# Retimed schedule tables: output-projection weight loads and the start of the partial projection in the last head group, plus the window layout of even tiles

A Trainium2 kernel in Tile, reviewed for correctness before it was run.

## The reference

~~~python
import numpy as np
import jax
import jax.numpy as jnp
def _softmax(x, axis=-1):
    return jax.nn.softmax(x, axis=axis)
def _gelu(x):
    return jax.nn.gelu(x, approximate=True)
def _silu(x):
    return jax.nn.silu(x)
def _sigmoid(x):
    return jax.nn.sigmoid(x)
def _layernorm(x, axis=-1, eps=1e-05):
    m = jnp.mean(x, axis=axis, keepdims=True)
    v = jnp.var(x, axis=axis, keepdims=True)
    return (x - m) / jnp.sqrt(v + eps)
def _scatter_add(tgt, idx, src, axis=0):
    return tgt.at[idx].add(src)
def _segment_sum(src, seg, n):
    return jax.ops.segment_sum(src, seg, n)
kernel_name = 'mk_xattn_ffn_d1_seqx_r4_2a1544'
def setup_inputs(seed: int=0):
    np.random.seed(seed)
    _w = jnp.asarray
    def _rec_inputs():
        import jax
        import jax.numpy as jnp
        _rk = jax.random.key(seed)
        x = 7.22e-05 + 1 * jax.random.normal(jax.random.fold_in(_rk, 1), (16, 100, 512), jnp.float32)
        _lenS = 100 - jax.random.randint(jax.random.fold_in(_rk, 7), (16,), 0, max(1, 100 // 4) + 1, jnp.int32)
        _lenS2 = 361 - jax.random.randint(jax.random.fold_in(_rk, 8), (16,), 0, max(1, 361 // 4) + 1, jnp.int32)
        _ctx_2048P = jax.random.normal(jax.random.fold_in(_rk, 11), (16, 16, 512), jnp.float32)
        _ctx_2048c = jax.random.dirichlet(jax.random.fold_in(_rk, 511), 0.3 * jnp.ones((16,), jnp.float32), (16, 361))
        _ctx_2048t = jnp.einsum('bsk,bkd->bsd', _ctx_2048c, _ctx_2048P)
        _ctx_2048t = _ctx_2048t * jax.lax.rsqrt(jnp.mean(jnp.square(_ctx_2048t)) + 1e-12) * 0.953939
        ctx_2048 = -0.000514642 + 1.00011 * (_ctx_2048t + 0.3 * jax.random.normal(jax.random.fold_in(_rk, 611), (16, 361, 512), jnp.float32))
        return (x, ctx_2048)
    x, ctx_2048 = _rec_inputs()
    def _L0_xattn_setup():
        import jax, jax.numpy as jnp
        import numpy as np
        D_MODEL = 512
        NUM_HEADS = 16
        HEAD_DIM = D_MODEL // NUM_HEADS
        def _fq_sym(x, axis):
            s = jnp.max(jnp.abs(x), axis=axis, keepdims=True) / 127.0
            s = jnp.maximum(s, 1e-08)
            q = jnp.clip(jnp.round(x / s), -127.0, 127.0) * s
            return x + jax.lax.stop_gradient(q - x)
        def _fq_unsigned(x, axis):
            s = jnp.max(x, axis=axis, keepdims=True) / 255.0
            s = jnp.maximum(s, 1e-08)
            q = jnp.clip(jnp.round(x / s), 0.0, 255.0) * s
            return x + jax.lax.stop_gradient(q - x)
        key = jax.random.key(seed)
        ks = jax.random.split(key, 8)
        B, N, M, C = (2, 512, 128, D_MODEL)
        return {'x': jax.random.normal(ks[0], (B, N, C), jnp.float32), 'cond': jax.random.normal(ks[1], (B, M, C), jnp.float32), 'Wq': jax.random.normal(ks[2], (C, C), jnp.float32) * 0.02, 'bq': jnp.zeros((C,), jnp.float32), 'Wkv': jax.random.normal(ks[3], (C, 2 * C), jnp.float32) * 0.02, 'bkv': jnp.zeros((2 * C,), jnp.float32), 'Wp': jax.random.normal(ks[4], (C, C), jnp.float32) * 0.02, 'bp': jnp.zeros((C,), jnp.float32)}
    _L0_xattn_all = _L0_xattn_setup()
    _L0_xattn_in = {k: v for k, v in _L0_xattn_all.items() if k in ('Wq', 'bq', 'Wkv', 'bkv', 'Wp', 'bp')}
    del _L0_xattn_all
    def _L0_ffn_setup():
        import jax, jax.numpy as jnp
        import numpy as np
        NORM_EPS = 1e-05
        def _quant_input(x):
            s = 127.0 / jnp.clip(jnp.max(jnp.abs(x), axis=-1, keepdims=True), 1e-05, None)
            return jnp.clip(jnp.round(x * s), -128.0, 127.0) / s
        def _rmsnorm(x, w, eps):
            return x * jax.lax.rsqrt(jnp.mean(x * x, axis=-1, keepdims=True) + eps) * w
        key = jax.random.key(seed)
        k0, k1, k2 = jax.random.split(key, 3)
        dim, hidden = (512, 1408)
        x = jax.random.normal(k0, (4, 512, dim), dtype=jnp.float32)
        w13 = jax.random.normal(k1, (2 * hidden, dim), dtype=jnp.float32) * 0.02
        w2 = jax.random.normal(k2, (dim, hidden), dtype=jnp.float32) * 0.02
        norm_w = jnp.ones((hidden,), dtype=jnp.float32)
        return {'x': x, 'w13': w13, 'w2': w2, 'norm_w': norm_w}
    _L0_ffn_all = _L0_ffn_setup()
    _L0_ffn_in = {k: v for k, v in _L0_ffn_all.items() if k in ('w13', 'w2', 'norm_w')}
    del _L0_ffn_all
    return {'x': x, 'ctx_2048': ctx_2048, 'L0_xattn_Wq': _L0_xattn_in['Wq'], 'L0_xattn_bq': _L0_xattn_in['bq'], 'L0_xattn_Wkv': _L0_xattn_in['Wkv'], 'L0_xattn_bkv': _L0_xattn_in['bkv'], 'L0_xattn_Wp': _L0_xattn_in['Wp'], 'L0_xattn_bp': _L0_xattn_in['bp'], 'L0_ffn_w13': _L0_ffn_in['w13'], 'L0_ffn_w2': _L0_ffn_in['w2'], 'L0_ffn_norm_w': _L0_ffn_in['norm_w']}
def reference(x, ctx_2048, L0_xattn_Wq, L0_xattn_bq, L0_xattn_Wkv, L0_xattn_bkv, L0_xattn_Wp, L0_xattn_bp, L0_ffn_w13, L0_ffn_w2, L0_ffn_norm_w):
    import jax
    import jax.numpy as jnp
    def _L0_xattn_ref(x, cond, Wq, bq, Wkv, bkv, Wp, bp):
        import jax, jax.numpy as jnp
        import numpy as np
        D_MODEL = 512
        NUM_HEADS = 16
        HEAD_DIM = D_MODEL // NUM_HEADS
        def _fq_sym(x, axis):
            s = jnp.max(jnp.abs(x), axis=axis, keepdims=True) / 127.0
            s = jnp.maximum(s, 1e-08)
            q = jnp.clip(jnp.round(x / s), -127.0, 127.0) * s
            return x + jax.lax.stop_gradient(q - x)
        def _fq_unsigned(x, axis):
            s = jnp.max(x, axis=axis, keepdims=True) / 255.0
            s = jnp.maximum(s, 1e-08)
            q = jnp.clip(jnp.round(x / s), 0.0, 255.0) * s
            return x + jax.lax.stop_gradient(q - x)
        B, N, C = x.shape
        H, hd = (NUM_HEADS, HEAD_DIM)
        q = (x @ Wq + bq).reshape(1, B * N, H, hd)
        kv = (cond @ Wkv + bkv).reshape(1, -1, 2, H, hd)
        k, v = (kv[:, :, 0], kv[:, :, 1])
        scale = 1.0 / np.sqrt(hd).astype(np.float32)
        q = jnp.transpose(q * scale, (0, 2, 1, 3))
        k = jnp.transpose(k, (0, 2, 1, 3))
        v = jnp.transpose(v, (0, 2, 1, 3))
        q = _fq_sym(q, axis=-1)
        k = _fq_sym(k, axis=-1)
        v = _fq_sym(v, axis=2)
        attn = jnp.einsum('bhqd,bhkd->bhqk', q, k)
        attn = jax.nn.softmax(attn.astype(jnp.float32), axis=-1)
        attn = _fq_unsigned(attn, axis=-1)
        out = jnp.einsum('bhqk,bhkd->bhqd', attn, v)
        out = jnp.transpose(out, (0, 2, 1, 3)).reshape(B, N, C)
        return out @ Wp + bp
    def _L0_ffn_ref(x, w13, w2, norm_w):
        import jax, jax.numpy as jnp
        import numpy as np
        NORM_EPS = 1e-05
        def _quant_input(x):
            s = 127.0 / jnp.clip(jnp.max(jnp.abs(x), axis=-1, keepdims=True), 1e-05, None)
            return jnp.clip(jnp.round(x * s), -128.0, 127.0) / s
        def _rmsnorm(x, w, eps):
            return x * jax.lax.rsqrt(jnp.mean(x * x, axis=-1, keepdims=True) + eps) * w
        xq = _quant_input(x)
        x13 = jnp.einsum('bsd,fd->bsf', xq, w13)
        x1, x3 = jnp.split(x13, 2, axis=-1)
        gated = jnp.square(jax.nn.relu(x1)) * x3
        inner = _rmsnorm(gated, norm_w, NORM_EPS)
        iq = _quant_input(inner)
        out = jnp.einsum('bsh,dh->bsd', iq, w2)
        return out
    x = x + _L0_xattn_ref(_layernorm(x, axis=-1), ctx_2048, L0_xattn_Wq, L0_xattn_bq, L0_xattn_Wkv, L0_xattn_bkv, L0_xattn_Wp, L0_xattn_bp)
    x = x + _L0_ffn_ref(_layernorm(x, axis=-1), L0_ffn_w13, L0_ffn_w2, L0_ffn_norm_w)
    return x
_drawn_inputs = setup_inputs
def setup_inputs(seed=0):
    import zlib
    import numpy as np
    out = dict(_drawn_inputs(seed))
    spreads = {'L0_xattn_bq': (0.0, 2.0),
     'L0_xattn_bkv': (0.0, 0.1),
     'L0_xattn_bp': (0.0, 0.1),
     'L0_ffn_norm_w': (1.0, 0.2)}
    factors = {'L0_xattn_Wq': 3.69}
    for name, (base, spread) in spreads.items():
        noise = np.random.default_rng([zlib.crc32(name.encode()), seed]).standard_normal(out[name].shape)
        drawn = base * np.exp(spread * noise) if base else spread * noise
        out[name] = jnp.asarray(drawn.astype(out[name].dtype))
    for name, factor in factors.items():
        out[name] = (out[name] * factor).astype(out[name].dtype)
    return out
~~~

## The kernel before

This version passed the check below.

Parts that the change does not touch are left out, as marked.

~~~python
import math
from contextlib import ExitStack
import concourse.bass as bass
import concourse.tile as tile
from concourse import mybir
from concourse.masks import make_identity
from concourse._compat import with_exitstack
F32 = mybir.dt.float32
F32R = mybir.dt.float32r
F16 = mybir.dt.float16
BF16 = mybir.dt.bfloat16
I8 = mybir.dt.int8
U8 = mybir.dt.uint8
U16 = mybir.dt.uint16
AF = mybir.ActivationFunctionType
ALU = mybir.AluOpType
AX = mybir.AxisListType
PSUM = bass.MemoryType.PSUM
DRAM = bass.MemoryType.DRAM
P = 128
C = 512
H = 16
HD = 32
NQ = 1600
NK = 5776
KB = 126
NB = 46
NKP = NB * KB
NP = 22
NT = 13
G = 4
HID = 1408
NF = 11
NR = (NB - NP) // 2
LN255 = math.log(255.0)
MAGIC = 12582912.0
TWO_1024 = float(2**73 + 25 * 2**60)
LAG = 4
WHEN = {
    "context": -5.0, "high": -2.3, "low": -2.0, "max": 0.4, "keep": 0.7, "scale": 1.0, "inverse": 1.35,
    "round": 1.8, "values": 1.5, "split": 1.9, "turn": 8.8, "first": 7.8, "every": 2.7, "load": -7.1,
    "stats": -5.0, "root": -3.6, "invert": -2.6, "apply": -1.4, "move": 0.15, "project": 2.2, "codes": 2.6, "store": 3.4,
}
MAXIMA = ((23, 0, 0, 24, 32), (35, 1, 24, 36, 64), (41, 2, 36, 42, 128))
CODES = (
    (1, 0, 4, 0, 128), (1, 4, 23, 0, 32), (1, 23, 46, 0, 32), (2, 4, 8, 32, 128), (3, 8, 24, 32, 64), (5, 24, 40, 32, 64),
)
PLAN = {
    "keys": (
        ((-4, 0), (2, 4), (4, 6), (6, 8), (8, 10), (10, 12)),
        ((12, 14), (14, 16), (16, 18), (18, 20), (20, 22), (22, 24)),
        ((24, 26), (26, 28), (28, 30), (30, 32), (32, 34), (34, 36)),
        ((36, 38), (38, 40), (40, 42), (42, 44), (44, 46), (48, 49)),
    ),
    "query": ((0, 4, 5), (14, 14, 18), (25, 27, 29), (39, 41, 43)),
    "copy": ((8, 10, 11), (19, 21, 23), (31, 33, 35), (50, 50, 51)),
    "max": (
        *((31 + i, 0, 0, 30, 16 * i, 16 * i + 16) for i in range(8)),
        (39, 1, 30, 38, 0, 64), (40, 1, 30, 38, 64, P), (44, 2, 38, 44, 0, 64), (45, 2, 38, 44, 64, P), (46, 3, 44, NB),
    ),
    "finish": (47, 48),
    "divide": (
        (49, 0, 23, 0, HD), (49, 23, NB, 0, HD), (50, 0, 4, HD, P), (51, 4, 8, HD, P), (51, 8, 24, HD, 2 * HD),
        (53, 24, 40, HD, 2 * HD), (55, 40, NB, HD, 2 * HD), (57, 8, 16, 2 * HD, P), (59, 16, 24, 2 * HD, P),
        (61, 24, 32, 2 * HD, P), (63, 32, 40, 2 * HD, P), (65, 40, NB, 2 * HD, P),
    ),
    "end": (
        (49, 0, 23, 0, HD), (49, 23, NB, 0, HD), (50, 0, 4, HD, P), (51, 4, 16, HD, P), (52, 16, 28, HD, P),
        (53, 28, 38, HD, P), (53, 38, NB, HD, P),
    ),
    "prefetch": (46, 47, 47, 48),
    "store": (2, 5, 8, 8),
    "warm": (4, 2, 4, 4),
}
LAST = {
    "keys": (
        ((-4, 0), (4, 5), (6, 7), (8, 9), (10, 11), (11, 12)),
        tuple((n, n + 1) for n in range(12, 24, 2)),
        tuple((n, n + 1) for n in range(24, 36, 2)),
    ),
    "query": ((0, 4, 5), (14, 14, 18), (25, 27, 29)),
    "copy": ((8, 9, 10), (19, 21, 22), (31, 33, 34)),
    "warm": (4, 4, 4, 4, 4, 4, 4),
    "weights": (4, 5, 7, 7, 9),
    "load": (-1, 1),
    "project": (2, 2, 2, 2, 3, 3, 3, 3),
    "busy": (4, 0, 0),
    "add": 3,
    "store": 4,
    "piece": (36, 37, 38, 39, 40, 41, 42, 43),
    "ahead": (45, 46, 47, 47, 48, 48, 49, 49),
    "end": (4, 4, 4, 4, 3),
    "windows": (
        (("unit", 16), ("turn", 8), ("unit", "unit", 8), ("unit", 8), (6,)),
        ((13,), ("turn", "unit", 8), ("unit", 3), ("unit", "unit", 14), (8,)),
    ),
}
WINDOWS = (
    (("turn", 6, "unit"), ("unit", 3), ("unit", 20), ("unit", 7), (10,)),
    (("unit", 3), ("turn", "unit", 8), ("unit", 3), ("unit", 20), (12,)),
)
FIRST = 3
PAIRED = range(4, NT - 1)
START = (
    ("values", 4), ("norm", 0), ("codes", 0), ("project", 1), ("keep", 0), ("norm", 1), ("values", 3), ("codes", 1),
    ("scale", 0), ("up", 0, 0), ("relu", 0, 0), ("keep", 1), ("scale", 1), ("values", 2), ("gate", 0, 0),
    ("up", 1, 0), ("relu", 1, 0), ("values", 1), ("open",), ("load", 2), ("turn", 2), ("part", 8), ("part", 9),
    ("busy", 3), ("part", 10), ("gate", 1, 0), ("part", 11), ("part", 12), ("part", 13), ("part", 14),
    ("part", 15), ("project", 2), ("up", 0, 1), ("relu", 0, 1), ("part", 16), ("gate", 0, 1), ("up", 1, 1),
    ("part", 17), ("part", 18), ("part", 19), ("relu", 1, 1), ("norm", 2), ("part", 20), ("part", 21),
    ("part", 22), ("gate", 1, 1), ("part", 23), ("up", 0, 2), ("relu", 0, 2), ("part", 24), ("up", 1, 2),
    ("relu", 1, 2), ("codes", 2), ("gate", 0, 2), ("keep", 2), ("gate", 1, 2), ("up", 2, 0), ("part", 25),
    ("part", 26), ("quant", 0), ("part", 27), ("scale", 2), ("part", 28), ("part", 29), ("part", 30),
    ("spread", 0, 0), ("relu", 2, 0), ("part", 31), ("part", 32), ("spread", 0, 1), ("gather",),
    ("gate", 2, 0), ("part", 33), ("part", 34), ("quant", 1), ("up", 2, 1), ("turn", 3), ("load", 3),
    ("relu", 2, 1), ("down", 0), ("project", 3), ("out", 0), ("spread", 1, 0), ("up", 2, 2), ("relu", 2, 2),
    ("norm", 3), ("spread", 1, 1), ("codes", 3), ("gate", 2, 1), ("turn", 4), ("down", 1), ("keep", 3),
    ("scale", 3), ("load", 4), ("gate", 2, 2),
)
EACH = (
    ("quant", -1), ("project", 1), ("out", -2), ("up", 0, 0), ("load", 2), ("relu", 0, 0), ("norm", 1), ("up", 0, 1),
    ("relu", 0, 1), ("gate", 0, 0), ("spread", -1, 0), ("spread", -1, 1), ("codes", 1), ("up", 0, 2), ("turn", 2),
    ("down", -1), ("relu", 0, 2), ("gate", 0, 1), ("scale", 1), ("keep", 1), ("gate", 0, 2),
)
CHUNKS = ((1536, 1024, 1536, 1024, 656), (1024, 1536, 1024, 1536, 656))
@with_exitstack
def xattn_ffn(ctx: ExitStack, tc: tile.TileContext, xin, ctxt, wq, bq, wkv, bkv, wp, bp, w13, w2, nw, out):
    nc = tc.nc
    qscale = 1.0 / math.sqrt(HD)
    dram = ctx.enter_context(tc.tile_pool(name="dram", bufs=1, space=DRAM))
    const = ctx.enter_context(tc.tile_pool(name="const", bufs=1))
    o_dram = dram.tile([NQ, 3 * P], F32, name="o_dram")
    x1_dram = dram.tile([NQ, C], F32, name="x1_dram")
    q_dram = dram.tile([C, NT * P], BF16, name="q_dram")
    b_dram = dram.tile([H // G, 2, 2 * P], F32, name="b_dram")
    ident_f = const.tile([P, P], F32, name="ident_f")
    make_identity(nc, ident_f)
    ident_b = const.tile([P, P], BF16, name="ident_b")
    nc.vector.tensor_copy(ident_b, ident_f)
    ones_f = const.tile([P, P], F32, name="ones_f")
    nc.vector.memset(ones_f, 1.0)
    ones_m = const.tile([P, P], F32R, name="ones_m")
    ones_l = const.tile([P, P], F32R, name="ones_l")
    with tc.tile_pool(name="mask", bufs=1) as mask:
        mrow = mask.tile([P, P], F32, name="mrow")
        nc.vector.tensor_copy(ones_m, ones_f)
        nc.vector.memset(mrow[:, 0:2], 0.0)
        nc.vector.tensor_copy(ones_m[:, 0:2], mrow[:, 0:2])
        nc.vector.tensor_copy(ones_l, ones_m.bitcast(F32))
        nc.vector.memset(mrow[:, 2:], 0.0)
        nc.vector.tensor_copy(ones_l[:, P - (NKP - NK) :], mrow[:, P - (NKP - NK) :])
    pick = const.tile([P, NB - NP - 1], F16, name="pick")
    nc.vector.memset(pick, 0.0)
    nc.vector.memset(pick[:, NR - 1 : NR], -1.0)
    eps_t = const.tile([P, 1], F32, name="eps_t")
    nc.vector.memset(eps_t, 1e-5)
    def bias_parts(f, dst, p0=0):
        m0, m1 = (ident_f[p0 : p0 + 2, p0 + i : p0 + i + 1] for i in (0, 1))
        nc.vector.tensor_copy(dst, f)
        nc.vector.tensor_tensor(f, f, dst.bitcast(F32), ALU.subtract)
        nc.vector.tensor_scalar(f, f, m1, None, ALU.mult)
        nc.vector.scalar_tensor_tensor(dst, dst.bitcast(F32), m0, f, ALU.mult, ALU.add)
    def split(raw, hi, lo, eng):
        nc.scalar.copy(hi, raw)
        eng.tensor_tensor(lo, raw, hi.bitcast(F32), ALU.subtract)
    sv_all = const.tile([P, 4], F32, name="sv_all")
    og = const.tile([P, NT, 2 * HD], F32, name="og")
    ends = ctx.enter_context(tc.tile_pool(name="ends", bufs=1, side="right"))
    kb1 = ends.tile([P, NB * P // 2], F32, name="kb1")
    gen = ctx.enter_context(ExitStack())
    genp = gen.enter_context(tc.tile_pool(name="genp", bufs=1, side="right"))
    kb0 = genp.tile([P, NB * P // 2], F32, name="kb0")
    vraw = genp.tile([P, NB + 4, P + 2], F32, name="vraw")[:, :, 0:P]
    kints = [b.bitcast(BF16).rearrange("p (t c) -> p t c", c=P) for b in (kb0, kb1)]
    early = ctx.enter_context(tc.tile_pool(name="early", bufs=1))
    window = early.ring(38656)
    v8 = window.tile([P, NB, P], I8, name="v8")
    stack = [window.tile([P, 8, 3 * HD], BF16, name=f"stack{i}") for i in range(2)]
    qTs, kTs = [], []
    for i in range(2):
        qTs.append(window.tile([3 * HD, NQ], BF16, name=f"qT{i}"))
        kTs.append(window.tile([3 * HD, NKP], BF16, name=f"kT{i}"))
    att = ctx.enter_context(ExitStack())
    main = att.enter_context(tc.tile_pool(name="main", bufs=1))
    bkv_r = main.tile([P, 2 * P], F32R, name="bkv_r")
    qs = main.tile([P, NT, H], F32, name="qs")
    nqs = main.tile([P, NT, H], F32, name="nqs")
    qsp = main.tile([P, H // 2], F32, name="qsp")
    nqsp = main.tile([P, H // 2], F32, name="nqsp")
    usum = main.tile([P, 2, 50], F32, name="usum")
    ring = att.enter_context(tc.tile_pool(name="ring", bufs=2))
    codes = [main.tile([P, NB - NP, P], F16, name=f"codes{i}") for i in range(2)]
    pairc = [main.tile([P, NP * P // 2], U16, name=f"pairc{i}") for i in range(2)]
# ... lines 194 to 204 left out
    def load(g, t):
        if g < H // G and t < NB:
            cbs[g, t] = genp.tile([P, 4, P], F32, name=f"cb_{g}_{t}", tag="cb", bufs=3)
            (nc.sync if live else nc.scalar).dma_start(cbs[g, t], ctxt[:, t])
    def prefetch(g, i):
        if i < 4:
            if i == 0:
                wts_g[g] = genp.tile([P, 4, 2 * P], F32, name=f"wkv_{g}", tag="wkv", bufs=1)
# ... lines 213 to 217 left out
    def unit_pe(g, t, kb):
        if t == 0 and kb == 0:
            kint[g] = kints[g % 2]
            ks[g] = ring.tile([P, NB, G], F32, name=f"ks_{g}", tag="ks")
        if kb == 0 and t % 2 == 0:
            batch["pp", g, t // 2] = psa.tile([P, 2, 2 * P], F32, name=f"pp_{g}_{t}", tag="pp")
# ... lines 224 to 233 left out
    def pair_max(g, u):
        batch["am", g, u] = ring.tile([P, 2, G], F32, name=f"am_{g}_{u}", tag="am", bufs=3)
# ... lines 236 to 253 left out
    def keys_inverse(g, u):
        batch["rs", g, u] = ring.tile([P, 2, G], F32, name=f"rs_{g}_{u}", tag="rs", bufs=3)
# ... lines 256 to 268 left out
    tops = genp.tile([P, 4, P], F32, name="tops")
# ... lines 270 to 273 left out
    def values_turn(g, n, pool, tag="tr"):
        fin["pt"] = pool.tile([P, n, P], F32, name=f"vmt_{g}", tag=tag)
        for i in range(n):
            nc.tensor.transpose(fin["pt"][:, i, :], tops[:, i, :], ident_f)
    def values_scale(g):
        vmx = genp.tile([P, 1], F32, name=f"vmx_{g}", tag="vmx", bufs=1)
        nc.vector.reduce_max(vmx, fin["pt"].rearrange("p n c -> p (n c)"), axis=AX.X)
        nc.vector.tensor_scalar(sv_all[:, g : g + 1], vmx, 1.0 / 127.0, 1e-8, ALU.mult, ALU.max)
        fin["rsv"] = genp.tile([P, 1], F32, name=f"rsv_{g}", tag="rsv", bufs=1)
# ... lines 283 to 285 left out
    def values_spread(g, pool, tag="tr"):
        fin["pb"] = pool.tile([P, P], F32, name=f"rsvb_{g}", tag=tag)
# ... lines 288 to 302 left out
    def keys_split(h, c0, parts=(0, 1, 2)):
        g, hh = divmod(h, G)
        n = span(h, c0)
        if 0 in parts:
# ... lines 307 to 309 left out
            exp_["kd", h, c0] = ring.tile([P, 8, HD], F32, name=f"kd_{h}_{c0}", tag="kd", bufs=1)
# ... lines 311 to 322 left out
    def keys_turn(h, c0, pool):
        n = span(h, c0)
        st = exp_.pop(("st", h, c0))
        pt = exp_["pt", h, c0] = pool.tile([3 * HD, 8, P], BF16, name=f"kt_{h}_{c0}", tag="tr")
# ... lines 327 to 337 left out
    def values_copy(h, i):
        hh = h % G
        if i == 0:
            v16[h] = ring.tile([P, NB, HD], F16, name=f"v16_{h}", tag="v16")
        b0, b1 = (0, NB // 2) if i == 0 else (NB // 2, NB)
        nc.gpsimd.tensor_copy(v16[h][:, b0:b1, :], v8[:, b0:b1, hh * HD : (hh + 1) * HD])
    def values_sum(h, pool):
        ps = exp_["vs", h] = pool.tile([NR, 2 * HD], F32, name=f"vs_{h}", tag="tr")
# ... lines 346 to 353 left out
    def values_sum_keep(h, eng=nc.sync):
        ps = exp_.pop(("vs", h))
        exp_["s32", h] = ring.tile([NR, 2 * HD], F32, name=f"s32_{h}", tag="s32", bufs=1)
        exp_["row0", h] = ring.tile([NR, 2 * HD], F16, name=f"row0_{h}", tag="row0", bufs=1)
# ... lines 358 to 360 left out
    def values_rest(h):
        r = exp_["row1", h] = ring.tile([NR, 2 * HD], F16, name=f"row1_{h}", tag="row1", bufs=1)
# ... lines 363 to 365 left out
    CH = (480, 480, 448)
# ... lines 367 to 396 left out
    with (
        tc.tile_pool(name="pro", bufs=2) as pro,
        tc.tile_pool(name="pps", bufs=1, space=PSUM) as pps,
        tc.manual_schedule(),
    ):
        wkh = pro.tile([P, 4, 2 * P], F32R, name="wkh", bufs=1)
        wkl = pro.tile([P, 4, 2 * P], F32R, name="wkl", bufs=1)
        wqh = pro.tile([P, 4, C], F32R, name="wqh", bufs=1)
        wql = pro.tile([P, 4, C], F32R, name="wql", bufs=1)
        bkv_f = pro.tile([P, 2 * P], F32, name="bkv_f", bufs=1)
        bkv_p = pro.tile([P, 2 * P], F32R, name="bkv_p", bufs=1)
        bq_r = pro.tile([P, C], F32R, name="bq_r", bufs=1)
        ones_r = pro.tile([P, P], F32R, name="ones_r", bufs=1)
# ... lines 410 to 420 left out
        def staged(name, src, rows=P):
            raw = parts[name] = pro.tile([P, C], F32, name=name, tag="raw", bufs=6)
# ... lines 423 to 426 left out
        def context_high(t):
            raw = parts[f"cr_{t}"].rearrange("p (k c) -> p k c", c=P)
            parts["h", t] = pro.tile([P, 4, P], F32R, name=f"ch_{t}", tag="ch", bufs=3)
            nc.scalar.copy(parts["h", t], raw)
        def context_low(t):
            raw = parts.pop(f"cr_{t}").rearrange("p (k c) -> p k c", c=P)
            lo = parts["l", t] = pro.tile([P, 4, P], F32R, name=f"cl_{t}", tag="cl", bufs=3)
            (nc.vector if t % 3 else nc.gpsimd).tensor_tensor(lo, raw, parts["h", t].bitcast(F32), ALU.subtract)
        def first_unit(t):
            hi, lo = parts.pop(("h", t)), parts.pop(("l", t))
            if t % 2 == 0:
                batch["pp", 0, t // 2] = pps.tile([P, 2, 2 * P], F32, name=f"pp_0_{t}", tag="pp", bufs=4)
# ... lines 439 to 443 left out
        def norm_load(t):
            xn = pairs["xn", t] = pro.tile([P, C], F32, name=f"xn_{t}", tag="xn", bufs=3)
# ... lines 446 to 450 left out
        def norm_stats(t):
            st = pro.tile([P, 6], F32, name=f"st_{t}", tag="st")
            mv = pairs["mv", t] = pro.tile([P, 2], F32, name=f"mv_{t}", tag="mv")
            nc.vector.bn_stats(st, pairs["xn", t])
            nc.vector.bn_aggr(mv, st)
        def norm_root(t):
            sd = pairs["sd", t] = pro.tile([P, 1], F32, name=f"sd_{t}", tag="sd")
# ... lines 458 to 465 left out
        def query_transpose(t):
            pt = pps.tile([P, 4, P], F32, name=f"xnt_{t}", tag="xnt")
# ... lines 468 to 471 left out
        def query_move(t):
            pt = pairs.pop(("xT", t))
            xh = pairs["xh", t] = pro.tile([P, 4, P], F32R, name=f"xh_{t}", tag="xh")
            xl = pairs["xl", t] = pro.tile([P, 4, P], F32R, name=f"xl_{t}", tag="xl")
            nc.scalar.copy(xh, pt)
            nc.vector.tensor_tensor(xl, pt, xh.bitcast(F32), ALU.subtract)
        def query_project(t):
            xh, xl = pairs.pop(("xh", t)), pairs.pop(("xl", t))
            pq = pairs["pq", t] = pps.tile([P, C], F32, name=f"pq_{t}", tag="pq", bufs=2)
# ... lines 481 to 484 left out
        def query_codes(t):
            pq = pairs.pop(("pq", t)).rearrange("p (h d) -> p h d", d=HD)
            am = pro.tile([P, H], F32, name=f"qam_{t}", tag="qam")
            nc.vector.tensor_reduce(am, pq, AX.X, ALU.max, apply_absolute_value=True)
            nc.vector.tensor_scalar(qs[:, t, :], am, 1.0 / 127.0, 1e-8 / qscale, ALU.mult, ALU.max)
            rq = pro.tile([P, H], F32, name=f"rq_{t}", tag="rq", bufs=1)
            nc.vector.reciprocal(rq, qs[:, t, :])
            qi = pairs["qi", t] = pro.tile([P, C], I8, name=f"qi_{t}", tag="qi", bufs=1)
# ... lines 493 to 502 left out
        def query_store(t):
            q16 = pro.tile([P, C], BF16, name=f"q16_{t}", tag="q16", bufs=1)
            nc.scalar.copy(q16, pairs.pop(("qi", t)))
            q16T = pro.tile([P, 4, P], BF16, name=f"q16T_{t}", tag="q16T")
# ... lines 507 to 518 left out
        ks[0] = ring.tile([P, NB, G], F32, name="ks_0", tag="ks")
# ... lines 520 to 538 left out
        for t in range(NB):
# ... lines 540 to 550 left out
            if t % 8 == 7 or t in (43, NB - 1):
# ... lines 552 to 554 left out
                if t < 40:
                    at(t + WHEN["turn"] - (2.5 if t == 39 else 0), keys_turn, 0, c0, pps)
                    at(t + WHEN["turn"] - (2.5 if t == 39 else 0), keys_keep, 0, c0)
        for t, i, t0, t1, n in MAXIMA:
            for c0 in range(0, P, n):
# ... lines 560 to 564 left out
        for t in range(NT):
            n = WHEN["first"] + WHEN["every"] * t
            for name, fn in (
                ("load", norm_load),
# ... lines 569 to 578 left out
            at(n, query_transpose, t)
        n = WHEN["first"] + WHEN["every"] * 7 + WHEN["store"] + 4
        at(n, query_load, 0, 0, 8 * P)
        at(WHEN["first"] + WHEN["every"] * (NT - 1) + WHEN["codes"] + 0.5, query_scales)
        at(NB, bias_load, 1)
        for i in range(4):
# ... lines 585 to 588 left out
    late = att.enter_context(tc.tile_pool(name="late", bufs=1, reuse_waits="tile"))
    score = [late.tile([P, NKP], F32, name=f"score{i}") for i in range(2)]
    for s in score:
        nc.gpsimd.memset(s[:, NK:], -1e30)
    small = att.enter_context(tc.tile_pool(name="small", bufs=4))
    psa = ctx.enter_context(tc.tile_pool(name="psa", bufs=1, space=PSUM, reuse_waits="tile"))
    scores_ps = att.enter_context(ExitStack())
    sps = scores_ps.enter_context(tc.tile_pool(name="sps", bufs=1, space=PSUM, reuse_waits="tile"))
    with tc.manual_schedule():
# ... lines 598 to 601 left out
        NTI = len(tiles)
        plan = [
            {"pool": [], "turn": [], "pe": [], "dve": [], "act0": [], "act": [], "late": [], **{f"w{c}": [] for c in range(5)}}
            for _ in range(NTI + 8)
        ]
        def put(n, where, fn, *args, first=False):
            plan[n][where].insert(0 if first else len(plan[n][where]), lambda: fn(*args))
        def plan_keys(h, n, turn, c0):
            if turn > n + 1:
                put(n, "pool", keys_split, h, c0, (0, 1))
                put(n + 1, "pool", keys_split, h, c0, (2,))
            else:
                put(n, "pool", keys_split, h, c0)
            put(turn, "turn", keys_turn, h, c0, psa)
            put(turn, "act0", keys_keep, h, c0)
        def plan_values(h, n0, n1, n2):
            put(n0, "pool", values_copy, h, 0)
            put(n1, "pool", values_copy, h, 1)
            put(n2, "turn", values_sum, h, psa)
            put(n2, "act0", values_sum_keep, h)
            put(n2 + 1, "pool", values_rest, h, first=True)
            put(n2 + 1, "act", values_rest_keep, h)
        def plan_codes(g, n, *args):
            put(n, "pool", values_divide, g, *args)
            put(n, "act", values_round, g, *args)
        def plan_pair(g, u, n):
            for t in (0, 1):
                for kb in range(4):
                    put(n + t, "pe", unit_pe, g, 2 * u + t, kb)
                put(n + t, "act", load, g, 2 * u + t + 3)
            put(n + 1, "dve", pair_max, g, u)
            put(n + 1, "act", pair_keep, g, u, first=True)
            put(n + 2, "pool", keys_scale, g, u)
            put(n + 2, "dve", keys_inverse, g, u)
            put(n + 3, "pool", keys_round, g, u)
        def open_last():
            gen.close()
            pool = ctx.enter_context(tc.tile_pool(name="last", bufs=1, side="right", reuse_waits="tile"))
            last["bp"] = pool.tile([1, C], F32, name="bp_s")
            nc.scalar.dma_start(last["bp"], bp)
            last["wp"] = pool.tile([P, 4, C], F32, name="wp_s")
            last["x"] = pool.tile([P, C], F32, name="x_s")
            last["o"] = pool.tile([P, 3 * P], F32, name="o_s")
            last["oT"] = pool.tile([P, 3, P], F32, name="oT_s")
            last["og"] = pool.tile([P, NT, 2 * HD], F32, name="og7")
            last_w[0] = [pool.tile([P, 8, CH[0]], F32R, name=f"w13{p}_0") for p in "hl"]
        def weight_load(kb):
            nc.scalar.dma_start(last["wp"][:, kb, :], wp[:, kb, :])
        def weight_scale(kb):
            w = last["wp"][:, kb, :]
            nc.gpsimd.tensor_scalar(w, w, sv_all[:, kb : kb + 1], None, ALU.mult)
# ... lines 653 to 655 left out
        def part_turn(j):
            r = height[j]
            pt = last["pt"] = psa.tile([P, 4, P], F32, name=f"pot_{j}", tag="pp")
# ... lines 659 to 663 left out
        def part_project(j, i, kb):
            r = height[j]
            if i == 0 and kb == 0:
                last["po"] = psa.tile([P, C], F32, name=f"ppo_{j}", tag="pp")
# ... lines 668 to 676 left out
        def keep_busy(first, tag="pp"):
            if first:
                batch["busy"] = psa.tile([P, 2 * P], F32, name="busy", tag=tag)
            nc.tensor.matmul(batch["busy"], ident_f, last["wp"][:, 3, 0 : 2 * P], start=True, stop=True)
        def warm_up(n):
            busy = psa.tile([P, C], F32, name="warm", tag="oacc")
            for _ in range(n):
                nc.tensor.matmul(busy, ident_b[0 : 3 * HD, :], kT[0][:, 0:C], start=True, stop=True)
        def keep_warm(h):
            busy = psa.tile([P, C], F32, name="warm", tag="pp")
            for _ in range(2):
                nc.tensor.matmul(busy, ident_b[0 : 3 * HD, :], kT[h][:, 0:C], start=True, stop=True)
        T = {}
        tail_ps = []
        def open_tail():
            T["nw"] = window.tile([P, HID], F32, name="nw_b")
            T["x1s"] = [window.tile([P, C], F32, name=f"x1_{i}") for i in range(4)]
            T["hTs"] = [window.tile([P, 4, P], F32R, name=f"hT_{i}") for i in range(3)]
            T["xn"] = window.tile([P, C], F32, name="xn2")
            T["rl"] = [window.tile([P, CH[0]], F32, name=f"rl_{i}") for i in range(2)]
            T["inv1"] = window.tile([P, NT], F32, name="inv1")
            T["tiny"] = window.tile([P, 2, 24], F32, name="tiny")
            T["rw"] = [window.tile([P, CH[0]], F32, name=f"rw_{i}") for i in range(2)]
            T["gq"] = window.tile([P, HID], BF16, name="gq")
            T["gT"] = window.tile([P, NF, P], F32R, name="gT")
# ... lines 702 to 708 left out
        def turn_ps(name, dtype, shape):
            T["turn"] = T.get("turn", 0) + 1
            if tail_ps and T["turn"] % 2:
                return tail_ps[0].tile(shape, dtype, name=name, tag="t4")
            return psa.tile(shape, dtype, name=name, tag="tr")
# ... lines 714 to 733 left out
        def a_project(t):
            r = height[t]
            po = T["po", t] = psa.tile([P, C], F32, name=f"po_{t}", tag="pp")
# ... lines 737 to 772 left out
        def b_up(t, c):
# ... lines 774 to 776 left out
            p1 = tail_ps[0].tile([P, 512], F32, name=f"p1_{t}_{c}", tag="p1", bufs=2)
            p3 = tail_ps[0].tile([P, 512], F32, name=f"p3_{t}_{c}", tag="p3", bufs=2)
# ... lines 779 to 820 left out
            nc.vector.tensor_scalar(inv2, inv2, 1.0 / 127.0, None, ALU.mult)
            nc.vector.reciprocal(s1, inv2)
            nc.vector.tensor_tensor(s1, s1, rr, ALU.mult)
            for f0, f1 in ((0, 768), (768, HID)):
                nc.vector.tensor_scalar(g[:r, f0:f1], g[:r, f0:f1], s1, MAGIC, ALU.mult, ALU.add)
                nc.vector.tensor_scalar(gq[:r, f0:f1], g[:r, f0:f1], MAGIC, None, ALU.subtract)
        def b_turn(t, i):
            r = height[t]
            gq, gT = T["gq"], T["gT"]
            f0 = 8 * i
            n = min(8, NF - f0)
            pg = turn_ps(f"pg_{t}_{f0}", BF16, [P, n, P])
            for i in range(n):
                nc.tensor.transpose(pg[:, i, :r], gq[:r, (f0 + i) * P : (f0 + i + 1) * P], ident_b[:r, :r])
            nc.scalar.copy(gT[:, f0 : f0 + n, :r], pg[:, :n, :r])
        def b_down(t):
            r = height[t]
            gT = T["gT"]
            py = T["py", t] = psa.tile([P, C], F32, name=f"py_{t}", tag="oacc")
            for f in range(NF):
                for p in (0, 1):
                    nc.tensor.matmul(
                        py[:r], gT[:, f, :r], last_w[3][p][:, f, :], start=(f == 0 and p == 0), stop=(f == NF - 1 and p == 1)
                    )
        def b_out(t):
            r = height[t]
            py, x1 = T.pop(("py", t)), T.pop(("x1", t))
            nc.vector.scalar_tensor_tensor(x1[:r], py[:r], tiny(t, r, 19), x1[:r], ALU.mult, ALU.add)
            nc.sync.dma_start(out[t * P : t * P + r, :], x1[:r])
        for g in range(H // G):
            base = g * 50
            h = g * G
            own = LAST if g + 1 == H // G else PLAN
            for hx, starts in zip(range(h + 1, min(h + 5, H)), own["keys"]):
                for i, (n, turn) in enumerate(starts):
                    if base + n >= 0:
                        plan_keys(hx, base + n, base + turn, 8 * i)
            if g == 0:
                put(2, "act", query_load, h, 8 * P, NQ)
                for c, *fn in (
                    (0, warm_up, 5), (1, keys_turn, 0, 40, psa), (1, keys_keep, 0, 40), (1, values_max, 0, 3, 42, NB),
                    (2, values_turn, 0, 4, psa, "oacc"), (2, values_scale, 0), (2, values_diag, 0),
                    (2, keys_turn, 0, 44, psa), (2, keys_keep, 0, 44),
                    (4, values_spread, 0, psa, "oacc"), (4, values_keep, 0),
                ):
                    put(0, f"w{c}", *fn)
                for n in range(1, LAG):
                    for c in range(5):
                        put(n, f"w{c}", warm_up, 3 if c in (1, 3) else 1)
                put(2, "w3", values_sum, 0, psa)
                put(2, "w3", values_sum_keep, 0, nc.scalar)
                put(2, "w4", values_rest, 0)
                put(3, "act0", values_rest_keep, 0, nc.scalar)
                for n, *args in (*CODES, *((n - 50, *args) for n, *args in PLAN["divide"] if n > 53)):
                    put(n, "pool", values_divide, 0, *args)
                    put(n, "act0" if args[0] == 0 else "act", values_round, 0, *args)
                put(2, "pool", values_copy, 0, 0)
                put(2, "pool", values_copy, 0, 1)
            for hx, loads, copies in zip(range(h + 1, min(h + 5, H)), own["query"], own["copy"]):
                for i in range(3):
                    put(base + loads[i], "act", query_load, hx, 0, NQ, (i,))
                plan_values(hx, *(base + n for n in copies))
            if g + 1 == H // G:
                for n, k in enumerate(LAST["warm"]):
                    for _ in range(k):
                        put(base + n, "pe", keep_warm, h)
                for kb in range(4):
                    put(base + LAST["weights"][0], "act", weight_load, kb)
                    put(base + LAST["weights"][1 + kb], "late", weight_scale, kb)
                for j in range(NT):
                    n = base + 6 + 3 * j
                    put(n + LAST["load"][0], "act", part_load, j, True)
                    put(n + 1, "turn", part_turn, j)
                    put(n + 1, "act0", part_keep, j)
                    put(n + LAST["load"][1], "act", part_load, j, False)
                    for i in (0, 1):
                        for kb in range(4):
                            put(n + LAST["project"][4 * i + kb], "pe", part_project, j, i, kb)
                    for i in range(3):
                        if len(plan[n + 1 + i]["turn"]) == (i == 0):
                            for kb in range(LAST["busy"][i]):
                                put(n + 1 + i, "pe", keep_busy, kb == 0, "tr")
                    put(n + LAST["add"], "dve", part_add, j)
                    put(n + LAST["store"], "act0", part_store, j)
                for k in range(8):
                    n = base + LAST["piece"][k]
                    put(n, "act", piece_load, k)
                    put(n + 2, "act", piece_high, k)
                    put(n + 3, "pool", piece_low, k)
                for k in range(8, 16):
                    put(base + LAST["ahead"][k - 8], "act", piece_load, k)
                put(base + 46, "act", open_tail)
                for n in range(45, 50):
                    for kb in range(LAST["end"][n - 45]):
                        put(base + n, "pe", keep_busy, kb == 0)
                put(base + 47, "act", norm_weights)
                put(base + 46, "act", a_load, 0)
                put(base + 46, "act", a_load, 1)
                put(base + 48, "turn", a_turn, 0)
                put(base + 49, "pe", a_project, 0)
                put(base + 49, "turn", a_turn, 1)
                break
            for u in range(NB // 2):
                plan_pair(g + 1, u, base + 2 * u)
            for i, n in enumerate(PLAN["warm"]):
                for _ in range(n):
                    put(base + NB + i, "pe", keep_warm, h + 3)
            for n, *args in PLAN["max"]:
                put(base + n, "dve", values_max, g + 1, *args)
            n0, n1 = (base + n for n in PLAN["finish"])
            put(n0, "turn", values_turn, g + 1, 4, psa)
            put(n0, "dve", values_scale, g + 1)
            put(n1, "pool", values_diag, g + 1, first=True)
            plan[n1]["pe"].insert(1, lambda g=g: values_spread(g + 1, psa))
            put(n1, "act", values_keep, g + 1, first=True)
            for n, *args in PLAN["end" if g + 2 == H // G else "divide"]:
                plan_codes(g + 1, base + n, *args)
            if g + 2 < H // G:
                put(base + NB, "act", bias_load, g + 2)
                for i in range(4):
                    put(base + PLAN["prefetch"][i], "act", prefetch, g + 2, i)
        rTs = {}
        packed = {}
        oacc = {}
        turns = [*range(NP, NB), *range(NP)]
        def turned(n, bl):
            return rTs[n, 0][:, bl, :] if bl < NP else rTs[n, 1][:, bl - NP, :]
        def av(n, a, b):
            h, t = tiles[n]
            if t < NT - 1:
                if t == 0 and a == 0:
                    oacc[h] = psa.tile([P, NT, HD], F32, name=f"oacc_{h}", tag="oacc")
                for bl in turns[a:b]:
                    nc.tensor.matmul(
                        oacc[h][:, t, :],
                        turned(n, bl),
                        v16[h][:, bl, :],
                        start=(bl == turns[0]),
# ... lines 959 to 974 left out
        def evacuate(h, n, t0):
# ... lines 976 to 981 left out
            ru = small.tile([P, 13], F32, name=f"ru_{h}_{t0}", tag="ru")
            late = h == H - 1
            (nc.vector if late else nc.gpsimd).tensor_tensor(
                ru[:, :k], usum[:, 0, n1 - k : n1], usum[:, 1, n1 - k : n1], ALU.add
            )
            if late:
                nc.vector.reciprocal(ru[:, :k], ru[:, :k])
            else:
# ... lines 990 to 993 left out
                if i and h < H - G:
                    for j in range(4):
                        put(n + LAG + PLAN["store"][j], "turn", store, h - 1, j)
                return
            nc.vector.tensor_tensor(
# ... lines 999 to 1012 left out
        def exponentials(which, i):
# ... lines 1014 to 1023 left out
            if i == 0:
                pk = packed[n] = late.tile([P, NP // 2, P], U16, name=f"pk_{n}", tag="pk", bufs=3)
                nc.sync.dma_start_transpose(pk, pairc[n % 2])
                return
            r = rTs[n, 1] = late.tile([P, NB - NP, P], F16, name=f"rT_{n}", tag="rT", bufs=4)
# ... lines 1029 to 1037 left out
        def unpack(n):
            r = rTs[n, 0] = late.tile([P, NP, P], F16, name=f"rU_{n}", tag="rU", bufs=2)
# ... lines 1040 to 1045 left out
        for n in range(NTI):
# ... lines 1047 to 1055 left out
            mx = small.tile([P, 5], F32, name=f"mx_{n}", tag="mx")
            col = 0
            quarters = list(todo["pe"])
            for c in range(5):
                w = CHUNKS[n % 2][c]
                which = (n + c) % 2
                sl = sps.tile([P, 1024 if which else 1536], F32, name=f"sl_{n}_{c}", tag=f"sl{which}")
# ... lines 1063 to 1090 left out
                for fn in todo[f"w{c}"]:
                    fn()
                for what in (WINDOWS if n < NTI - 50 else LAST["windows"])[n % 2][c]:
                    if what == "turn":
                        for fn in todo["turn"]:
                            fn()
                        for fn in todo["act0"]:
                            fn()
                        if pend is not None:
                            exponentials(pend, 1)
                            pend = None
                    elif what == "unit":
                        if quarters:
                            quarters.pop(0)()
# ... lines 1105 to 1110 left out
                if c == 3:
                    m1 = small.tile([P, 1], F32, name=f"m1_{n}", tag="m1")
                    nc.gpsimd.tensor_scalar(m1, mx[:, 0:1], mx[:, 1:2], mx[:, 2:3], ALU.max, ALU.max)
                    for fn in todo["late"]:
                        fn()
            for fn in todo["dve"]:
                fn()
            for fn in todo["act"]:
                fn()
            s1 = qs[:, t, h : h + 1] if t < NT - 1 else qsp[:, h // 2 : h // 2 + 1]
            s2 = nqs[:, t, h : h + 1] if t < NT - 1 else nqsp[:, h // 2 : h // 2 + 1]
            m2 = small.tile([P, 1], F32, name=f"m2_{n}", tag="m2")
            nb = small.tile([P, 1], F32, name=f"nb_{n}", tag="nb")
# ... lines 1124 to 1135 left out
        tail_ps.append(ctx.enter_context(tc.tile_pool(name="tps", bufs=1, space=PSUM, reuse_waits="tile")))
# ... lines 1137 to 1145 left out
        def open_weights():
            att.close()
            wts = ctx.enter_context(tc.tile_pool(name="wts", bufs=1, reuse_waits="tile"))
            last_w[3] = [wts.tile([P, NF, C], F32R, name=f"w2{p}") for p in "hl"]
            for c in (1, 2):
                last_w[c] = [wts.tile([P, 8, CH[c]], F32R, name=f"w13{p}_{c}") for p in "hl"]
            T["og"] = wts.tile([P, len(PAIRED), 4 * HD], F32, name="og67")
# ... lines 1153 to 1155 left out
        steps = {
# ... lines 1157 to 1161 left out
            "load": a_load,
            "turn": a_turn,
            "project": a_project,
            "norm": a_norm,
# ... lines 1166 to 1182 left out
_INS = [
# ... lines 1184 to 1212 left out
def kernel(**inputs):
# ... lines 1214 to 1217 left out
    for i, a in enumerate(_layout(inputs)):
        arrays[f"in_{i}"] = a
        args.append(nc.dram_tensor(f"in_{i}", a.shape, mybir.dt.from_np(a.dtype), kind="ExternalInput").ap())
    args.append(nc.dram_tensor("out_0", (NQ, C), F32, kind="ExternalOutput").ap())
# ... lines 1222 to 1226 left out
~~~

## The change

The change spreads the four chunk loads of `wp` over several tiles of the last head group instead of issuing them together. Each chunk gets its own load tile and, two tiles later, its own scale tile. The partial output projection for the first twelve heads starts one tile later, through a new `"first"` entry. In the other groups, the even-tile windows move PE unit work later and issue sixteen AV matmuls behind the turn, to fill the PE more evenly.

~~~diff
--- before.py
+++ after.py
@@ -80,9 +80,10 @@
     ),
     "query": ((0, 4, 5), (14, 14, 18), (25, 27, 29)),
     "copy": ((8, 9, 10), (19, 21, 22), (31, 33, 34)),
     "warm": (4, 4, 4, 4, 4, 4, 4),
-    "weights": (4, 5, 7, 7, 9),
+    "weights": (4, 5, 6, 8, 6, 7, 8, 10),
+    "first": 7,
     "load": (-1, 1),
     "project": (2, 2, 2, 2, 3, 3, 3, 3),
     "busy": (4, 0, 0),
     "add": 3,
@@ -95,9 +96,9 @@
         ((13,), ("turn", "unit", 8), ("unit", 3), ("unit", "unit", 14), (8,)),
     ),
 }
 WINDOWS = (
-    (("turn", 6, "unit"), ("unit", 3), ("unit", 20), ("unit", 7), (10,)),
+    (("turn", 16), ("unit", 3), ("unit", 20), ("unit", 7), ("unit",)),
     (("unit", 3), ("turn", "unit", 8), ("unit", 3), ("unit", 20), (12,)),
 )
 FIRST = 3
 PAIRED = range(4, NT - 1)
@@ -884,12 +885,12 @@
                 for n, k in enumerate(LAST["warm"]):
                     for _ in range(k):
                         put(base + n, "pe", keep_warm, h)
                 for kb in range(4):
-                    put(base + LAST["weights"][0], "act", weight_load, kb)
-                    put(base + LAST["weights"][1 + kb], "late", weight_scale, kb)
+                    put(base + LAST["weights"][kb], "act", weight_load, kb)
+                    put(base + LAST["weights"][4 + kb], "late", weight_scale, kb)
                 for j in range(NT):
-                    n = base + 6 + 3 * j
+                    n = base + LAST["first"] + 3 * j
                     put(n + LAST["load"][0], "act", part_load, j, True)
                     put(n + 1, "turn", part_turn, j)
                     put(n + 1, "act0", part_keep, j)
                     put(n + LAST["load"][1], "act", part_load, j, False)
~~~

## The check

The check is the build for the chip, then a run in the instruction-level simulator with its race detector on. The run must end, and the outputs must be finite and agree with the reference within bounds. The ways it can end:

A. it passes
B. a data race: two accesses to the same memory (SBUF, PSUM or DRAM) that nothing orders, a PSUM bank conflict among them
C. a semaphore race: a wait that different increments can meet, or an increment or clear that is not ordered with a wait and can change what the wait sees
D. deadlock or hang: instructions wait on each other for ever, whether the build finds the cycle, the simulator stops, or the run times out
E. NaN or inf turns up in an output or on the way
F. wrong values: finite, but they differ from the reference by more than the check allows
G. a read of memory that was never written or still holds another tile's data, or an access out of bounds
H. the build refuses the kernel: no space, an operand or instruction that the hardware rules do not allow, or a check of the builder such as low-precision accumulation
I. the chip stops the program with an error

## The review, before the run

Base is 150 for the last group. Only timing tables move, so the question is which consumer now runs before its producer.

**Least trusted: `keep_busy` against the load of `wp` chunk 3.**
- `keep_busy` is not free of inputs. It multiplies `ident_f` by `last["wp"][:, 3, 0 : 2 * P]`.
- It is planned for part j only if `len(plan[n + 1 + i]["turn"]) == (i == 0)`. For i = 0 the turn list of tile n+1 must hold `part_turn` alone. `LAST["busy"]` is `(4, 0, 0)`, so only i = 0 matters.
- `LAST["keys"]` puts turns at 0, 5, 7, 9, 11, 12, then the odd tiles 13 to 23 and 25 to 35. `values_sum` adds 10, 22 and 34. Group 2 spills over only to base+1. The `store` turns are added later, in `evacuate`, after this test.
- Before, n+1 = base+7+3j. Tile 7 had a keys turn, tile 10 a `values_sum` and tile 13 a keys turn. The first `keep_busy` was therefore at base+16, long after all loads at base+4.
- After, n+1 = base+8+3j. Tile 8 has no other turn, so the length is 1 and four `keep_busy` calls enter `plan[base+8]["pe"]`.
- Chunk 3 is now loaded at `LAST["weights"][3]` = 8, in the `"act"` list. `todo["act"]` runs after the window loop, while `"pe"` entries are popped at each `"unit"` inside it.
- Tile 158 is even, and `LAST["windows"][0]` has four units: one in c0, two in c2, one in c3. `part_project` starts at base+9 and `keep_warm` ends at base+6, so these four entries are exactly the `keep_busy` calls.

All four matmuls are thus issued before any instruction has written `wp[:, 3, :]`. Tile orders a read after writes already traced; here there is none. The tile has a slot, since chunk 0 was written at base+4. Its chunk-3 bytes still carry the contents of the closed `genp` pool, which `open_last` replaced. The busy result is never consumed, but the read itself is illegal in the simulator. The later load only gets a write-after-read edge, which does not repair it.

**Weights for the real projection.** Loads at 4, 5, 6, 8 precede scales at 6, 7, 8, 10. Part 0 projects at base+9 and base+10. `oT` holds three chunks, scaled by base+8. Chunk 3 was already scaled after the first project step in the old version (9 against 8), so the partial projection evidently does not need it. Safe.

**`last["x"]`, `last["o"]`, `last["oT"]`, the part's `pp` tiles.** All part offsets shift together with stride 3, so reuse distances are unchanged. The last add is at base+46 and the last store at base+47; `a_load` 0 and 1 read early rows. Safe.

**End of the group, `pp` slot.** Part 12 now projects at base+45 and base+46, where the `"end"` `keep_busy` calls also sit in the `pp` tag. Each list holds eight entries for four units, with the projections first. The old version had the same excess at base+45, with `part_add` still to come in `"dve"`. If surplus entries are skipped, this is safe. If they are issued after `"dve"`, a busy tile would ask for the slot while `ppo_12` is open, which would be a slot deadlock. The drain lines are not visible, so some risk stays.

**`WINDOWS`.** Even tiles keep 46 AV steps (16+3+20+7) and four units. Index 24, the first unpacked block, is still reached in c2. The unit in c4 still comes before `pair_max` in `"dve"`. `values_spread` at the second unit moves from c1 to c2 and still precedes `values_keep`. Safe.

**Numerics.** No arithmetic changes.

Chances: A 4%, B 2%, C 1%, D 5%, E 3%, F 1%, G 82%, H 2%, I 0%.
Forecast: G.

## The result

The version read memory that it had not written, or went out of bounds.

~~~text
RuntimeError: Attempt to read data for sbuf tensor wp_s_18656 (id: 1891) accessed memory that's potentially conflicting with
  - kb0_100 (line 173, id: 17)
~~~

## The repair

A later version passed the same check. Against the failing version:

~~~diff
--- before.py
+++ after.py
@@ -75,19 +75,19 @@
 LAST = {
     "keys": (
         ((-4, 0), (4, 5), (6, 7), (8, 9), (10, 11), (11, 12)),
         tuple((n, n + 1) for n in range(12, 24, 2)),
         tuple((n, n + 1) for n in range(24, 36, 2)),
     ),
     "query": ((0, 4, 5), (14, 14, 18), (25, 27, 29)),
     "copy": ((8, 9, 10), (19, 21, 22), (31, 33, 34)),
     "warm": (4, 4, 4, 4, 4, 4, 4),
-    "weights": (4, 5, 6, 8, 6, 7, 8, 10),
+    "weights": (5, 6, 7, 4, 6, 7, 8, 10),
     "first": 7,
     "load": (-1, 1),
     "project": (2, 2, 2, 2, 3, 3, 3, 3),
     "busy": (4, 0, 0),
     "add": 3,
     "store": 4,
     "piece": (36, 37, 38, 39, 40, 41, 42, 43),
     "ahead": (45, 46, 47, 47, 48, 48, 49, 49),
     "end": (4, 4, 4, 4, 3),
~~~

## Why

**The fault.** Two table entries of the change cause it together: `"weights": (4, 5, 6, 8, 6, 7, 8, 10),` and `"first": 7,`. They move the first `keep_busy` of the last group ahead of the load of the bytes it reads.

`keep_busy` fills the PE with matmuls whose moving operand is `last["wp"][:, 3, 0 : 2 * P]`, which is chunk 3 of `wp`. In the last group, apart from the `LAST["end"]` calls from base+45 on, it is planned from `LAST["busy"]`, `(4, 0, 0)`, where `if len(plan[n + 1 + i]["turn"]) == (i == 0):` holds. For i = 0, `part_turn` must be the only turn of tile n+1.

- **Before.** `n = base + 6 + 3 * j` puts `part_turn` at base+7, base+10, base+13 and base+16. The first three share their tile with a keys turn, a `values_sum` and a keys turn. The first `keep_busy` therefore fell at base+16. All four chunks had been loaded at base+4.
- **After.** With `LAST["first"]` at 7, `part_turn` for j = 0 is at base+8. The keys turns are at 0, 5, 7, 9, 11, 12 and the odd tiles from 13, and the first `values_sum` from `LAST["copy"]` is at 10. When the condition is tested, base+8 holds no other turn, so four `keep_busy` calls enter its `"pe"` list.

The change also loads each chunk at its own tile, through `put(base + LAST["weights"][kb], "act", weight_load, kb)`. For chunk 3 that is base+8 as well. Within one tile, `"pe"` entries are popped at each `"unit"` inside the window loop, and `for fn in todo["act"]:` comes after that loop. The four matmuls are therefore traced before the DMA that fills chunk 3.

Tile orders a read after writes that are already traced, and here there is none. The tile already had its place from the load of chunk 0 at base+4. It lies in the pool that `open_last` opens after `gen.close()`. The chunk-3 bytes still counted as `kb0`, a tile of the closed `genp`. That is the message: a read of `wp_s_18656` conflicting with `kb0_100`.

**The repair.** It changes one line, to `"weights": (5, 6, 7, 4, 6, 7, 8, 10),`. Chunk 3 is loaded at base+4 again, four tiles before its first reader. Tile now sees the write first and makes the matmul wait for it.

This is a cure: the bytes that are read have been written. That they are not yet scaled does not matter, since no shown line uses the busy result.

The moves of chunks 0, 1 and 2 to base+5, base+6 and base+7 have nothing to do with the fault. Their scales at base+6, base+7 and base+8 still follow their loads.

The repaired version keeps `"first": 7` and the new `WINDOWS`, and it passes. The new `WINDOWS` are therefore not at fault, and the later start does no harm once chunk 3 is early.

**What is not settled.** The message names neither the instruction nor the chunk. Only chunk 3 was moved earlier by the repair, so the lateness of that load was the fault. The reader is found by counting. `weight_scale` for chunk 3 is at base+10, and `part_project` starts at base+9; both come after the load. The body of `part_project` is left out, but its place rules it out. The call site of `open_last` is not printed. Loading chunk 3 at base+7 should also be enough (not run).

## On a chip

By the code, probably no harm to the output: the matmuls would read leftover `kb0` bytes and write them to a `busy` PSUM tile that no shown line reads. The later load of chunk 3 would overwrite the SBUF bytes before their scaling at base+10. This rests on the code alone; it was not run on a chip.

## The review in hindsight

The review was right in cause and letter. The step that decided it was to ask what the filler matmul reads: "`keep_busy` is not free of inputs." It then evaluated the guard on `plan[n + 1 + i]["turn"]` for the old and the new start. That showed the first busy tile jumping from base+16 to base+8.

It next used the order inside one tile, `"pe"` entries in the windows and `"act"` entries after them, to settle the tie at base+8. It also foresaw that the bytes would still belong to the closed `genp` pool, which is what the message says with `kb0`.

The doubt it left open, the surplus `"pe"` entries at the end of the group, lay in lines that are left out. The repaired version keeps the later start and passes, which closes that doubt. There is no real flaw to name.

## What to carry to other kernels

When loads in a schedule table are spread out or moved later, list every reader of each chunk, including filler matmuls whose result is thrown away. When a start offset moves, evaluate again each condition that looks at the plan's lists, because it can switch instructions on in tiles that had none. Where producer and consumer share a tile, use the order in which that tile's lists are issued. A read traced before any write of its bytes gets no dependency on the later load.
